# A change to a kernel

A Trainium2 kernel in raw Bass. Each change is traced through the code before it is run; then its result is given, and at the end why.

## The inputs

From the reference program:

~~~python
kernel_name = 'mk_adaln_d1_jaxref_r8_5cd684'
~~~

The reference program's inputs, by name, type and shape:

~~~text
L0_attn_x: float32 [2, 1024, 128]
L0_attn_local_qkv_w: float32 [128, 96]
L0_attn_sparse_qkv_w: float32 [128, 96]
L0_attn_memory_bank: float32 [64, 32]
L0_attn_memory_proj_w: float32 [128, 32]
L0_attn_mem_out_w: float32 [64, 32]
L0_attn_mem_out_b: float32 [32]
L0_attn_pred_in_w: float32 [128, 32]
L0_attn_pred_in_b: float32 [32]
L0_attn_pred1_w: float32 [32, 64]
L0_attn_pred1_b: float32 [64]
L0_attn_pred2_w: float32 [64, 32]
L0_attn_pred2_b: float32 [32]
L0_attn_warboss_w: float32 [128, 128]
L0_attn_warboss_b: float32 [128]
L0_ffn_gate_W: float32 [8, 128]
L0_ffn_w1_e: float32 [8, 128, 512]
L0_ffn_w3_e: float32 [8, 128, 512]
L0_ffn_w2_e: float32 [8, 512, 128]
L0_ffn_w1_s: float32 [8, 128, 64]
L0_ffn_w3_s: float32 [8, 128, 64]
L0_ffn_w2_s: float32 [8, 64, 128]
L0_c: float32 [2, 128]
L0_wmod: float32 [128, 768]
~~~

## The kernel

This version passes the check below. Parts that the changes do not touch are left out, as marked.

~~~python
import math
from contextlib import ExitStack
import concourse.bass as bass
from concourse import mybir
F32 = mybir.dt.float32
BF16 = mybir.dt.bfloat16
ALU = mybir.AluOpType
ACT = mybir.ActivationFunctionType
X = mybir.AxisListType.X
P = 128
NEG = -3.0e38
def normal_quantile(tail):
    low, high = 0.0, 8.0
    for _ in range(60):
        mid = (low + high) / 2
        low, high = (mid, high) if math.erfc(mid / math.sqrt(2)) / 2 > tail else (low, mid)
    return low
def build(nc, io):
    x_d, out_d = io["L0_attn_x"], io["out"]
    B, S, D = x_d.shape
    HD = io["L0_attn_memory_bank"].shape[1]
    MEM = io["L0_attn_memory_bank"].shape[0]
    E, _, F = io["L0_ffn_w1_e"].shape
    NS, _, FS = io["L0_ffn_w1_s"].shape
    NT = S // P
    TT = B * NT
    FC = F // P
    KTOP = max(1, int(S * 0.1))
    ROUNDS = (KTOP + 7) // 8
    SCALE = HD ** -0.5
    GRP = 512
    NG = S // GRP
    TG = GRP // P
    assert B == 2 and D == P and NS * FS == F and HD == 32 and MEM == 64 and E == NT
    ctx = ExitStack()
    with ctx:
        def sb(name, shape, dt=F32):
            return ctx.enter_context(nc.sbuf_tensor(name, shape, dt))
        def sem(name):
            return ctx.enter_context(nc.semaphore(name))
        ident = sb("ident", [P, P])
        ones = sb("ones", [P, P])
        earlier = sb("earlier", [P, E, E])
# ... lines 44 to 54 left out
        bank = sb("bank", [MEM, HD])
# ... lines 56 to 86 left out
        om = sb("om", [P, TT, HD + MEM])
        mstat = sb("mstat", [P, 3, TT])
        xhat = xh[:].rearrange("p s b d -> p (s b) d")
        qs = sb("qs", [P, B, 2, P])
        s_all = sb("s_all", [P, TT, S])
# ... lines 92 to 98 left out
        thr = sb("thr", [P, TT])
# ... lines 100 to 105 left out
        kwork = sb("kwork", [P, S])
        k8 = sb("k8", [P, 8])
        k16 = sb("k16", [P, 16])
        krank = sb("krank", [P, 16])
        kpick = sb("kpick", [P, 16])
# ... lines 111 to 119 left out
        kflag = sb("kflag", [1, 1], mybir.dt.int32)
        pool_tick = sb("pool_tick", [1, 1])
        tick = sb("tick", [1, 1])
        gabs = kwork[:, 0:S // 2].rearrange("p (k b d) -> p k b d", k=2, b=B)
        cs = sb("cs", [P, 2, P])
        csT = sb("csT", [P, 2, P])
        h2T = sb("h2T", [P, S])
        lg = sb("lg", [P, NT, E])
        g1 = sb("g1", [P, NT])
        cmp1, cmp2 = (kwork[:, h * S // 2:(h + 1) * S // 2].rearrange("p (t e j) -> p t e j", t=NT, e=E) for h in range(2))
        rank = sb("rank", [P, NT, E])
        gates = sb("gates", [P, NT, E])
# ... lines 132 to 140 left out
              sb("gu1", [P, FC, GRP])]
        acc = x_sb[:, 0:NT, :]
        pb = [ctx.enter_context(nc.psum_tensor(f"pb{n}", [P, 2, 512], F32)) for n in range(4)]
        def bank_of(n):
            return pb[n // 2][:, n % 2, :]
        names = """l_c l_x l_wmod l_small l_pool l_w0 l_w1 l_ws cst filled acc0 c_exp c_silu m_ps gb_raw gb_done
        tr_w tr_c fold_ps fold_c weights ln_st ln_sd
        a_xh a_tr a_hs a_pa a_qk a_gl a_pb a_ev mem_s mem_e mem_d
        qs0 b_qs b_sl b_sc b_nm b_se b_sn b_el b_tr b_ev b_pv b_rl b_no
        k_abs k_cnt k_up k_u k_th k_y k_m1 k_r k_m2 thr_r k_good k_sum k_flag k_slow0 k_slow1
        t_e t_p t_tr t_ev t_pv t_rs t_no t_cs t_ct t_cc t_xm t_x1 t_st
        h_st h_sd h_rs h_xh h_tr h_hs h_hi h_lo h_lg s_hi s_lo w_hi w_lo g_sub g_exp
        f_up f_sg f_gu f_dn f_ac o_add out_done dve_step""".split()
        q = {n: sem(n) for n in names}
        l_w = [q["l_w0"], q["l_w1"]]
        x_v = x_d.rearrange("b (t p) d -> p (b t) d", p=P)
        out_v = out_d.rearrange("b (t p) d -> p (b t) d", p=P)
        w1_d, w3_d, w2_d = io["L0_ffn_w1_e"], io["L0_ffn_w3_e"], io["L0_ffn_w2_e"]
        def column(a):
            return a.rearrange("(a b) -> a b", b=1)
# ... lines 161 to 173 left out
        SMALL_POOL = 16 * len(small[2::3])
        SMALL_REST = 16 * len(small) - SMALL_POOL
        def col(t, n):
            return t[:, n:n + 1] if isinstance(n, int) else t[:, bass.ds(n, 1)]
        turns = [(proj[:], HD), (predin[:], HD), (bank[:], HD), (memout[:], HD), (pred2[:], HD), (gateW[:], P)]
        block = ctx.enter_context(nc.Block())
# ... lines 180 to 187 left out
            def load_expert(e, s):
                for j, w in enumerate((w1_d, w3_d)):
                    sp.dma_start(w13[:, s, j, :], w[e]).then_inc(l_w[s], 16)
                sp.dma_start(w2[:, s, :, :], w2_d[e].rearrange("(c p) d -> p c d", p=P)).then_inc(l_w[s], 16)
# ... lines 192 to 212 left out
        def _(pool):
# ... lines 214 to 224 left out
            pool.iota(krank[:], pattern=[[-2, 16]], base=2 * (KTOP - 1) - S, channel_multiplier=0,
                      allow_small_or_imprecise_dtypes=True).then_inc(q["cst"], 1)
            pool.memset(gelu[:], 1.0).then_inc(q["filled"], 1)
            pool.memset(v[:], 1.0).then_inc(q["filled"], 1)
# ... lines 229 to 232 left out
            pool.wait_ge(q["gb_done"], 1)
            pool.tensor_scalar(g_sign, g_sign, -1.0, None, ALU.add).then_inc(q["gb_done"], 1)
            pool.wait_ge(q["gb_done"], 2)
            pool.tensor_tensor(g_abs, g_sign, gb, ALU.mult).then_inc(q["gb_done"], 1)
            pool.wait_ge(q["gb_done"], 3)
            pool.tensor_scalar(g_abs, g_abs, 0.25, None, ALU.max).then_inc(q["gb_done"], 1)
            pool.wait_ge(q["gb_done"], 4)
            pool.tensor_tensor(gb, g_abs, g_sign, ALU.mult).then_inc(q["gb_done"], 1)
            def split(n, slot):
                pool.tensor_copy(w13b[:, slot, 0, :, :], w13[:, slot, :, :]).then_inc(q["w_hi"], 1)
                pool.wait_ge(q["w_hi"], n)
                pool.tensor_tensor(w13b[:, slot, 1, :, :], w13[:, slot, :, :], w13b[:, slot, 0, :, :],
                                   ALU.subtract).then_inc(q["w_lo"], 1)
            pool.wait_ge(q["l_ws"], 48)
            pool.tensor_copy(w13sb[:, 0, :, :], w13s[:]).then_inc(q["s_hi"], 1)
            pool.wait_ge(q["s_hi"], 1)
            pool.tensor_tensor(w13sb[:, 1, :, :], w13s[:], w13sb[:, 0, :, :], ALU.subtract).then_inc(q["s_lo"], 1)
            for s in range(2):
                pool.wait_ge(l_w[s], 48)
# ... lines 252 to 262 left out
            def combined_slot(m, s):
                pool.wait_ge(q["t_ct"], m)
                pool.tensor_copy(cs[:, s, 0:HD + MEM], om[:, m - 1, :]).then_inc(q["t_cs"], 1)
            def sparse_tail(b):
                with pool.Fori(0, NT // 2) as i2:
                    for s in range(2):
                        combined_slot(i2 * 2 + (NT * b + s + 1), s)
            pool.wait_ge(q["b_no"], TT + 2)
            pool.memset(acc, 0.0).then_inc(q["acc0"], 1)
            pool.wait_ge(q["mem_d"], 1)
            def split_rest(b):
                with pool.Fori(1, E // 2) as e2:
# ... lines 275 to 291 left out
        def _(act):
# ... lines 293 to 299 left out
            act.wait_ge(q["l_c"], 16 * B)
            act.activation(sig[:, 0, :], cT[:], ACT.Exp, scale=-1.0).then_inc(q["c_exp"], 1)
            act.wait_ge(q["ln_st"], 1)
            act.activation(sdev[:], var[:], ACT.Sqrt).then_inc(q["ln_sd"], 1)
# ... lines 304 to 308 left out
            def first_h(n, s):
                act.wait_ge(q["a_tr"], n + 2)
                act.wait_ge(q["a_pb"], n)
                for b in range(B):
                    last = act.activation(hs[:, s, b, :], bank_of(s)[:, b * P:(b + 1) * P], ACT.Identity,
                                          scale=mcol[:, 1, b:b + 1], bias=mcol[:, 0, b:b + 1])
                last.then_inc(q["a_hs"], 1)
            def pair_out(i, n, s):
                act.wait_ge(q["a_pa"], n + 2)
                act.wait_ge(q["a_pb"], n + 1)
                pair = bank_of(2 + s).rearrange("p (k b d) -> p k b d", k=2, b=B)
                act.activation(gelu[0:2 * HD, :, :], pair[0:2 * HD, 1, :, :], ACT.Gelu, bias=bp[:, 0:1]).then_inc(q["a_gl"], 1)
                act.copy(qk_bt[:, :, i, :], pair[:, 0, :, :]).then_inc(q["a_qk"], 1)
            act.wait_ge(q["weights"], 1)
            act.wait_ge(q["filled"], 1)
            first_h(1, 0)
            with act.Fori(0, NT // 2 - 1) as i2:
                for s in range(2):
                    i = i2 * 2 + s
                    first_h(i + 2, 1 - s)
                    pair_out(i, i + 1, s)
            first_h(NT, 1)
            for s in range(2):
                pair_out(NT - 2 + s, NT - 1 + s, s)
            act.preload_act_table(ACT.Exp)
            act.wait_ge(q["mem_s"], 1)
            act.activation(om[:, :, HD:HD + MEM], om[:, :, HD:HD + MEM], ACT.Exp).then_inc(q["mem_e"], 1)
            def local_exp(i, b):
                n = i * 2 + (b + 1)
                act.wait_ge(q["b_nm"], n + 2)
                act.wait_ge(q["b_tr"], n)
                act.activation(el[:, b, :].rearrange("p (a c) -> p a c", a=2), pb[0][:, :, :], ACT.Exp, scale=SCALE,
                               bias=nml[:, b:b + 1]).then_inc(q["b_el"], 1)
            def turned_local(i, b):
                n = i * 2 + (b + 1)
                act.wait_ge(q["b_tr"], n + 2)
                act.wait_ge(q["b_pv"], n)
                act.copy(et[:, b, :, :].rearrange("p (a c) q -> p a (c q)", a=2), pb[2][:, :, :]).then_inc(q["b_ev"], 1)
            def spread(t):
                act.wait_ge(q["k_up"], t * 4 + 1)
                act.wait_ge(q["k_cnt"], t * 4 + 1)
                act.activation(ajunk[:, 0:S // 2], s_all[:, t, 0:S // 2], ACT.Abs, accum_out=kabs[:]).then_inc(q["k_abs"], 1)
            def count(t, r):
                act.wait_ge(q["k_up"], t * 4 + (r + 2))
                act.activation(ajunk[:], s_all[:, t, :], ACT.Sign, bias=col(kneg, t * 4 + r),
                               accum_out=col(kcount, t) if r == 3 else ksum[:]).then_inc(q["k_cnt"], 1)
            local_exp(0, 0)
            local_exp(0, 1)
            turned_local(0, 0)
            with act.Fori(1, NT) as i:
                act.wait_ge(q["b_sn"], i * 2 - 1)
                spread(i - 1)
                local_exp(i, 0)
                count(i - 1, 0)
                turned_local(i - 1, 1)
                count(i - 1, 1)
                local_exp(i, 1)
                count(i - 1, 2)
                turned_local(i, 0)
                count(i - 1, 3)
            turned_local(NT - 1, 1)
            act.wait_ge(q["b_sn"], TT)
            spread(NT - 1)
            for r in range(4):
                count(NT - 1, r)
            def sparse_exp(m, s):
                act.wait_ge(q["t_tr"], m)
                act.activation(el[:, s, :], s_all[:, m - 1, :], ACT.Exp, bias=col(snmax, m - 1)).then_inc(q["t_e"], 1)
            def turned_sparse(m, s):
                act.wait_ge(q["t_tr"], m + 2)
                act.wait_ge(q["t_pv"], m)
                act.copy(et[:, s, :, :].rearrange("p (a c) q -> p a (c q)", a=2), pb[2 - s][:, :, :]).then_inc(q["t_ev"], 1)
            def combined_copy(m, s):
                act.wait_ge(q["t_ct"], m + 2)
                act.wait_ge(q["t_xm"], m)
                act.copy(csT[:, s, :], bank_of(6 + s)[:, P:2 * P]).then_inc(q["t_cc"], 1)
            def stage(b, k, s, parts="tce"):
                m = k + (NT * b + 1)
                if "t" in parts:
                    turned_sparse(m, s)
                if "c" in parts:
                    combined_copy(m - 2, s)
                if "e" in parts:
                    sparse_exp(m + 2, s)
            def sparse_tail(b):
                stage(b, -2, 0, "e")
                stage(b, -1, 1, "e")
                stage(b, 0, 0, "te")
                stage(b, 1, 1, "te")
                with act.Fori(1, NT // 2 - 1) as i2:
                    for s in range(2):
                        stage(b, i2 * 2 + s, s)
                stage(b, NT - 2, 0, "tc")
                stage(b, NT - 1, 1, "tc")
                stage(b, NT, 0, "c")
                stage(b, NT + 1, 1, "c")
            def second_norm(b):
                act.wait_ge(q["h_st"], b + 1)
                act.activation(sdev[:, 0:NT], var[:, 0:NT], ACT.Sqrt).then_inc(q["h_sd"], 1)
                for g in range(NG):
                    act.wait_ge(q["h_tr"], NT * b + TG * (g + 1))
                    act.activation(h2T[:, g * GRP:(g + 1) * GRP], bank_of(g), ACT.Identity, scale=mcol[:, 3, b:b + 1],
                                   bias=mcol[:, 2, b:b + 1]).then_inc(q["h_hs"], 1)
                    act.activation(h2b[:, 0, g * GRP:(g + 1) * GRP], bank_of(g), ACT.Identity, scale=mcol[:, 3, b:b + 1],
                                   bias=mcol[:, 2, b:b + 1]).then_inc(q["h_hi"], 1)
                act.wait_ge(q["g_sub"], b + 1)
                act.activation(gates[:], lg[:], ACT.Exp).then_inc(q["g_exp"], 1)
                act.preload_act_table(ACT.Silu)
            def expert(place, t=None):
                for k in range(NG * FC):
                    n = place * (NG * FC) + (k + 1)
                    act.wait_ge(q["f_up"], n + 2)
                    act.wait_ge(q["f_gu"], n)
                    act.activation(silu[:, k % 2, :], bank_of(k % 2), ACT.Silu).then_inc(q["f_sg"], 1)
                    if t is not None:
                        if k == 0:
                            spread(t)
                        if k in (2, 4, 6, 7):
                            count(t, (2, 4, 6, 7).index(k))
            def experts(b):
                if b < B - 1:
                    expert(0, NT)
                    with act.Fori(1, E) as e:
                        expert(e, e + NT)
                    expert(E)
                else:
                    with act.Fori(0, E + 1) as e:
                        expert(e + (E + 1) * b)
# ... lines 437 to 444 left out
        def _(dve):
# ... lines 446 to 449 left out
            def step(ins):
                steps[0] += 1
                ins.then_inc(q["dve_step"], 1)
                dve.wait_ge(q["dve_step"], steps[0])
            def aggregate(t0, n, eps):
                st = stats[:, t0:t0 + n, :]
                step(dve.tensor_tensor(mean[:, 0:n], st[:, :, 1], st[:, :, 4], ALU.add))
                step(dve.tensor_tensor(lt[:, 0, 0:n], st[:, :, 1], st[:, :, 4], ALU.subtract))
                step(dve.tensor_tensor(lt[:, 1, 0:n], st[:, :, 2], st[:, :, 5], ALU.add))
                step(dve.tensor_tensor(lt[:, 0, 0:n], lt[:, 0, 0:n], lt[:, 0, 0:n], ALU.mult))
                step(dve.scalar_tensor_tensor(lt[:, 1, 0:n], lt[:, 0, 0:n], P / 4.0, lt[:, 1, 0:n], ALU.mult, ALU.add))
                step(dve.tensor_scalar(mean[:, 0:n], mean[:, 0:n], 0.5, None, ALU.mult))
                return dve.tensor_scalar(var[:, 0:n], lt[:, 1, 0:n], 1.0 / P, eps, ALU.mult, ALU.add)
# ... lines 463 to 473 left out
            step(last)
            aggregate(0, TT, 1e-5).then_inc(q["ln_st"], 1)
            dve.wait_ge(q["l_small"], SMALL_REST)
            dve.wait_ge(q["l_pool"], SMALL_POOL)
# ... lines 478 to 516 left out
            def normalise(i, n, s):
                dve.wait_ge(q["a_tr"], n)
                for b in range(B):
                    t = i + NT * b
                    last = dve.tensor_scalar(xh[:, s, b, :], x_sb[:, t, :], col(mean, t), col(rstd, t), ALU.subtract, ALU.mult)
                last.then_inc(q["a_xh"], 1)
            def rows_out(i, n, s):
                dve.wait_ge(q["a_pb"], n + 2)
                ps = pb[2 + s]
                dve.tensor_copy(v_bt[:, :, i, :, 0:HD], ps[:, :, 0:2 * HD].rearrange("p b (h c) -> p b h c", h=2)).then_inc(q["a_ev"], 1)
                dve.tensor_copy(om_bt[:, :, i, HD:HD + MEM], ps[:, :, 2 * HD:2 * HD + MEM]).then_inc(q["a_ev"], 1)
                dve.tensor_tensor(x1_bt[:, :, i, :], x_bt[:, :, i, :], ps[:, :, P:2 * P], ALU.add).then_inc(q["a_ev"], 1)
            dve.wait_ge(q["filled"], 2)
            step(dve.tensor_copy(tick[:], ones[0:1, 0:1]))
            for s in range(2):
                normalise(s, s + 1, s)
            with dve.Fori(0, NT // 2 - 1) as i2:
                for s in range(2):
                    i = i2 * 2 + s
                    normalise(i + 2, i + 3, s)
                    rows_out(i, i + 1, s)
            for s in range(2):
                rows_out(NT - 2 + s, NT - 1 + s, s)
            dve.wait_ge(q["a_ev"], 3 * NT + 6)
            mem = om[:, :, HD:HD + MEM]
            step(dve.tensor_reduce(mstat[:, 0, :], mem, X, ALU.max))
            dve.tensor_tensor(mem, mem, mstat[:, 0, :].unsqueeze(2).to_broadcast([P, TT, MEM]), ALU.subtract).then_inc(q["mem_s"], 1)
            dve.wait_ge(q["mem_e"], 1)
            step(dve.tensor_reduce(mstat[:, 1, :], mem, X, ALU.add))
            step(dve.reciprocal(mstat[:, 2, :], mstat[:, 1, :]))
            dve.tensor_tensor(mem, mem, mstat[:, 2, :].unsqueeze(2).to_broadcast([P, TT, MEM]), ALU.mult).then_inc(q["mem_d"], 1)
            def local_out(i, b):
                n = i * 2 + (b + 1)
                dve.wait_ge(q["b_pv"], n + 2)
                dve.reciprocal(rl[:, b:b + 1], bank_of(6 + b)[:, HD:HD + 1]).then_inc(q["b_rl"], 1)
                dve.wait_ge(q["b_rl"], n)
                dve.tensor_scalar(om[:, i + NT * b, 0:HD], bank_of(6 + b)[:, 0:HD], rl[:, b:b + 1], None,
                                  ALU.mult).then_inc(q["b_no"], 1)
            AIM = KTOP - 8
            Z = normal_quantile(AIM / S)
            SIGMA = math.sqrt(math.pi / 2) / (S // 2)
            MOVE = math.sqrt(2 * math.pi) * math.exp(Z * Z / 2) / S
            DAMP = (1.0, 0.8, 0.6)
            def guess(t):
                dve.wait_ge(q["k_abs"], t + 1)
                dve.tensor_scalar(kstep[:], kabs[:], -0.5 * MOVE * SIGMA, None, ALU.mult)
                dve.tensor_scalar(col(kneg, t * 4), kabs[:], -Z * SIGMA, None, ALU.mult).then_inc(q["k_up"], 1)
            def move(t, r):
                dve.wait_ge(q["k_cnt"], t * 4 + (r + 2))
                dve.wait_ge(q["k_up"], t * 4 + (r + 2))
                dve.tensor_scalar(kmove[:], ksum[:], float(S - 2 * AIM), kstep[:, 0:1], ALU.add, ALU.mult).then_inc(q["k_u"], 1)
                dve.wait_ge(q["k_u"], t * 3 + (r + 1))
                dve.scalar_tensor_tensor(col(kneg, t * 4 + (r + 1)), kmove[:], DAMP[r], col(kneg, t * 4 + r), ALU.mult,
                                         ALU.add).then_inc(q["k_up"], 1)
            def keep(t):
                dve.wait_ge(q["k_up"], t * 4 + 5)
                dve.tensor_scalar(kguess[:], col(kneg, t * 4 + 3), -1.0, None, ALU.mult).then_inc(q["k_th"], 1)
                dve.wait_ge(q["k_th"], t + 1)
                dve.scalar_tensor_tensor(kwork[:], s_all[:, t, :], kguess[:, 0:1], s_all[:, t, :], ALU.is_lt,
                                         ALU.mult).then_inc(q["k_y"], 1)
            def eight(t, half):
                dve.wait_ge(q["k_y" if half == 0 else "k_r"], t + 1)
                dve.memset(tick[:], 0.0)
                dve.max(k16[:, 8 * half:8 * half + 8], kwork[:]).then_inc(q["k_m1" if half == 0 else "k_m2"], 1)
            def strike(t):
                dve.wait_ge(q["k_m1"], t + 1)
                dve.memset(tick[:], 0.0)
                dve.match_replace(kwork[:], k16[:, 0:8], kwork[:], NEG).then_inc(q["k_r"], 1)
            def threshold(t):
                dve.wait_ge(q["k_cnt"], t * 4 + 5)
                dve.wait_ge(q["k_m2"], t + 1)
                dve.scalar_tensor_tensor(kpick[:], krank[:], col(kcount, t), k16[:], ALU.is_equal, ALU.mult,
                                         accum_out=col(thr, t)).then_inc(q["thr_r"], 1)
            def full_search(b):
                dve.wait_ge(q["thr_r"], NT * (b + 1) + 1)
                dve.tensor_scalar(kpick[:, 0:NT], thr[:, NT * b:NT * (b + 1)], 0.0, None, ALU.is_gt, ALU.add,
                                  accum_out=kfound[:]).then_inc(q["k_good"], 1)
                dve.wait_ge(q["k_sum"], b + 1)
                dve.tensor_scalar(kflag[:], bank_of(7)[0:1, 511:512], -1.0, float(S), ALU.mult, ALU.add).then_inc(q["k_flag"], 1)
                dve.wait_ge(q["k_flag"], b + 1)
                missing = dve.value_load(kflag[0:1, 0:1], min_val=0, max_val=S)
                slow, STEPS = q[f"k_slow{b}"], 2 * ROUNDS
                with dve.If(missing):
                    with dve.Fori(0, NT) as i:
                        dve.tensor_copy(kwork[:], s_all[:, i + NT * b, :]).then_inc(slow, 1)
                        for r in range(ROUNDS):
                            dve.wait_ge(slow, i * STEPS + (2 * r + 1))
                            dve.memset(tick[:], 0.0)
                            dve.max(k8[:], kwork[:]).then_inc(slow, 1)
                            dve.wait_ge(slow, i * STEPS + (2 * r + 2))
                            if r < ROUNDS - 1:
                                dve.memset(tick[:], 0.0)
                                dve.match_replace(kwork[:], k8[:], kwork[:], NEG).then_inc(slow, 1)
                            else:
                                last = (KTOP - 1) % 8
                                dve.tensor_copy(col(thr, i + NT * b), k8[:, last:last + 1])
                    dve.drain()
            def local_scores(i, b):
                n = i * 2 + (b + 1)
                dve.wait_ge(q["b_sl"], n)
                dve.wait_ge(q["b_el"], n)
                dve.tensor_scalar(junk[:].rearrange("p (a c) -> p a c", a=2), pb[0][:, :, :], -SCALE, None, ALU.mult,
                                  ALU.min, accum_out=nml[:, b:b + 1]).then_inc(q["b_nm"], 1)
            def sparse_scores(i, b):
                n = i * 2 + (b + 1)
                t = i + NT * b
                dve.wait_ge(q["b_sc"], n + 2)
                dve.tensor_scalar(s_all[:, t, :].rearrange("p (a c) -> p a c", a=2), pb[1][:, :, :], SCALE, None,
                                  ALU.mult, ALU.max, accum_out=col(smax, t)).then_inc(q["b_se"], 1)
                dve.wait_ge(q["b_se"], n + 1)
                dve.tensor_scalar(col(snmax, t), col(smax, t), -1.0, None, ALU.mult).then_inc(q["b_sn"], 1)
            def tile(i, guessed=True, kept=True):
                local_scores(i, 0)
                if guessed:
                    guess(i - 1)
                sparse_scores(i, 0)
                if guessed:
                    move(i - 1, 0)
                if kept:
                    keep(i - 2)
                    eight(i - 2, 0)
                if guessed:
                    local_out(i - 1, 0)
                local_scores(i, 1)
                if guessed:
                    move(i - 1, 1)
                sparse_scores(i, 1)
                if guessed:
                    move(i - 1, 2)
                if kept:
                    strike(i - 2)
                    eight(i - 2, 1)
                    threshold(i - 2)
                if guessed:
                    local_out(i - 1, 1)
            tile(0, False, False)
            tile(1, True, False)
            with dve.Fori(2, NT) as i:
                tile(i)
            guess(NT - 1)
            for r in range(3):
                if r == 0:
                    local_out(NT - 1, 0)
                move(NT - 1, r)
                if r == 0:
                    keep(NT - 2)
                    eight(NT - 2, 0)
                if r == 1:
                    strike(NT - 2)
                    eight(NT - 2, 1)
                    threshold(NT - 2)
                    local_out(NT - 1, 1)
            keep(NT - 1)
            eight(NT - 1, 0)
            strike(NT - 1)
            eight(NT - 1, 1)
            threshold(NT - 1)
            def sparse_mask(m, s):
                dve.wait_ge(q["t_e"], m + 2)
                dve.scalar_tensor_tensor(el[:, s, :], s_all[:, m - 1, :], col(thr, m - 1), el[:, s, :], ALU.is_ge,
                                         ALU.mult).then_inc(q["t_p"], 1)
            def sparse_out(m, s):
                dve.wait_ge(q["t_pv"], m + 2)
                dve.reciprocal(rs[:, s:s + 1], bank_of(6 + s)[:, HD:HD + 1]).then_inc(q["t_rs"], 1)
                dve.wait_ge(q["t_rs"], m)
                dve.wait_ge(q["t_ct"], m)
                dve.tensor_scalar(cs[:, s, HD + MEM:P], bank_of(6 + s)[:, 0:HD], rs[:, s:s + 1], None, ALU.mult).then_inc(q["t_no"], 1)
            def residual(m, s):
                dve.wait_ge(q["t_xm"], m + 2)
                dve.tensor_tensor(x1[:, m - 1, :], x1[:, m - 1, :], bank_of(6 + s)[:, 2 * P:3 * P], ALU.add).then_inc(q["t_x1"], 1)
                dve.wait_ge(q["t_x1"], m + 2)
                dve.bn_stats(stats[:, m - 1, :], x1[:, m - 1, :]).then_inc(q["t_st"], 1)
            def stage(b, k, s, parts="mor"):
                m = k + (NT * b + 1)
                if "m" in parts:
                    sparse_mask(m + 1, 1 - s)
                if "o" in parts:
                    sparse_out(m - 1, 1 - s)
                if "r" in parts:
                    residual(m - 2, s)
            def sparse_tail(b):
                stage(b, -1, 1, "m")
                stage(b, 0, 0, "m")
                stage(b, 1, 1, "mo")
                with dve.Fori(1, NT // 2 - 1) as i2:
                    for s in range(2):
                        stage(b, i2 * 2 + s, s)
                stage(b, NT - 2, 0)
                stage(b, NT - 1, 1, "or")
                stage(b, NT, 0, "or")
                stage(b, NT + 1, 1, "r")
            def second_norm(b):
                dve.wait_ge(q["t_st"], NT * (b + 1))
                aggregate(NT * b, NT, 1e-5).then_inc(q["h_st"], 1)
                dve.wait_ge(q["h_sd"], b + 1)
                dve.reciprocal(rstd[:, 0:NT], sdev[:, 0:NT]).then_inc(q["h_rs"], 1)
                dve.wait_ge(q["h_rs"], b + 1)
                for t in range(NT):
                    if t >= TG:
                        dve.wait_ge(q["h_tr"], NT * b + t - TG + 1)
                    dve.tensor_scalar(xhat[:, t % TG, :], x1[:, t + NT * b, :], mean[:, t:t + 1], rstd[:, t:t + 1],
                                      ALU.subtract, ALU.mult).then_inc(q["h_xh"], 1)
                for g in range(NG):
                    own = slice(g * GRP, (g + 1) * GRP)
                    dve.wait_ge(q["h_hi"], NG * b + g + 1)
                    dve.tensor_tensor(h2b[:, 1, own], h2T[:, own], h2b[:, 0, own], ALU.subtract).then_inc(q["h_lo"], 1)
                dve.wait_ge(q["h_lg"], b + 1)
                lps = bank_of(6)[:, 0:NT * E].rearrange("p (t e) -> p t e", e=E)
                step(dve.tensor_reduce(g1[:], lps, X, ALU.max))
                dve.tensor_tensor(lg[:], lps, g1[:].unsqueeze(2).to_broadcast([P, NT, E]), ALU.subtract).then_inc(q["g_sub"], 1)
            def softmax_gates(b):
                dve.wait_ge(q["g_exp"], b + 1)
                step(dve.tensor_reduce(g1[:], gates[:], X, ALU.add))
                step(dve.reciprocal(g1[:], g1[:]))
                step(dve.tensor_tensor(gates[:], gates[:], g1[:].unsqueeze(2).to_broadcast([P, NT, E]), ALU.mult))
            def compare_gates():
                mine = gates[:].unsqueeze(3).to_broadcast([P, NT, E, E])
                other = gates[:].unsqueeze(2).to_broadcast([P, NT, E, E])
                dve.tensor_tensor(cmp1, other, mine, ALU.is_gt)
                step(dve.tensor_tensor(cmp2, other, mine, ALU.is_equal))
            def break_ties():
                step(dve.tensor_tensor(cmp2.rearrange("p t e j -> p t (e j)"), cmp2.rearrange("p t e j -> p t (e j)"),
                                       earlier[:].rearrange("p e j -> p (e j)").unsqueeze(1).to_broadcast([P, NT, E * E]), ALU.mult))
            def rank_gates():
                step(dve.tensor_tensor(cmp1, cmp1, cmp2, ALU.add))
                step(dve.tensor_reduce(rank[:], cmp1, X, ALU.add))
            def select_gates():
                step(dve.tensor_scalar(rank[:], rank[:], 2.0, 0.5, ALU.is_lt, ALU.mult))
                step(dve.tensor_tensor(gates[:], gates[:], rank[:], ALU.mult))
            def chunk(place, k):
                n = place * (NG * FC) + (k + 1)
                dve.wait_ge(q["f_sg"], n + 2)
                dve.tensor_tensor(gu[k // FC][:, k % FC, :], silu[:, k % 2, :], bank_of(2 + k % 2), ALU.mult).then_inc(q["f_gu"], 1)
            def weigh(place, g, gate):
                dve.wait_ge(q["f_dn"], place * NG + (g + 3))
                dve.wait_ge(q["f_ac"], place * (NG * TG) + TG * (g + 1))
                for j in range(TG):
                    t = TG * g + j
                    dve.scalar_tensor_tensor(acc[:, t, :], bank_of(4 + g)[:, j * P:(j + 1) * P], gate(t), acc[:, t, :],
                                             ALU.mult, ALU.add).then_inc(q["f_ac"], 1)
            def experts(b):
                dve.wait_ge(q["acc0"], b + 1)
                place = (E + 1) * b
                gating = [lambda: softmax_gates(b), compare_gates, break_ties, rank_gates, select_gates]
                guesses = {1: guess, 3: lambda t: move(t, 0), 5: lambda t: move(t, 1), 7: lambda t: move(t, 2)}
                def up(place, t):
                    for k in range(NG * FC):
                        chunk(place, k)
                        if t is not None and k in guesses:
                            guesses[k](t)
                def down(place, gate, t):
                    if t is not None:
                        keep(t)
                        eight(t, 0)
                    weigh(place, 0, gate)
                    if t is not None:
                        strike(t)
                        eight(t, 1)
                        threshold(t)
                    weigh(place, 1, gate)
                for k in range(NG * FC):
                    chunk(place, k)
                    if 1 <= k <= len(gating):
                        gating[k - 1]()
                    if b < B - 1 and k in guesses:
                        guesses[k](NT)
                down(place, lambda t: 0.5 / NS, None)
                if b < B - 1:
                    with dve.Fori(0, E - 1) as e:
                        up(e + 1, e + (NT + 1))
                        down(e + 1, lambda t: gates[:, t, bass.ds(e, 1)], e + NT)
                    up(E, None)
                    down(E, lambda t: gates[:, t, E - 1:E], TT - 1)
                else:
                    with dve.Fori(0, E) as e:
                        up(e + (place + 1), None)
                        down(e + (place + 1), lambda t: gates[:, t, bass.ds(e, 1)], None)
                dve.wait_ge(q["f_ac"], (E + 1) * (b + 1) * (NG * TG) + 8)
                dve.wait_ge(q["gb_done"], 5)
                step(dve.tensor_tensor(acc, acc, gate_rows[:, 1, b, :].unsqueeze(1).to_broadcast([P, NT, P]), ALU.mult))
                own = x1[:, NT * b:NT * b + NT, :]
                dve.tensor_tensor(own, own, acc, ALU.add).then_inc(q["o_add"], 1)
            for b in range(B):
                full_search(b)
                sparse_tail(b)
                second_norm(b)
                experts(b)
        @block.tensor
        def _(pe):
            for name in ("a_tr", "a_pa", "a_pb", "b_sc", "b_tr", "b_pv", "t_tr", "t_pv", "t_ct", "t_xm",
                         "f_up", "f_dn"):
                pe.sem_inc(q[name], 2)
            def product(out, lhsT, rhs, start=True, stop=True):
                return pe.matmul(out, lhsT, rhs, start=start, stop=stop)
            pe.wait_ge(q["cst"], 4)
# ... lines 812 to 839 left out
            product(f1[:, 0:P], projT, ab[:, 0, :])
            product(f1[0:MEM, 2 * P:3 * P], bankT[:, 0:MEM], ab[:, 1, :]).then_inc(q["fold_ps"], 1)
            def transposed(n, s):
                pe.wait_ge(q["a_xh"], n + 2)
                pe.wait_ge(q["a_hs"], n)
                for b in range(B):
                    last = pe.transpose(bank_of(s)[:, b * P:(b + 1) * P], xh[:, s, b, :], ident[:])
                last.then_inc(q["a_tr"], 1)
            def projections(n, s):
                pe.wait_ge(q["a_hs"], n + 2)
                pe.wait_ge(q["a_qk"], n)
                pe.wait_ge(q["a_ev"], n * 3)
                both = hs[:, s, :, :].rearrange("p b d -> p (b d)")
                product(bank_of(2 + s)[0:2 * HD, 2 * P:4 * P], wp[:], both)
# ... lines 854 to 870 left out
            pe.wait_ge(q["a_qk"], NT + 2)
            pe.wait_ge(q["a_ev"], 3 * NT + 6)
            def local_scores(i, b):
                n = i * 2 + (b + 1)
                pe.wait_ge(q["b_qs"], n + 2)
                pe.wait_ge(q["b_el"], n + 1)
                for half in range(2):
                    keys = slice(NT * b + 4 * half, NT * b + 4 * half + 4)
                    last = product(pb[0][:, half, :], qs[:, b, 0, :], qk[:, keys, :])
                last.then_inc(q["b_sl"], 1)
            def sparse_scores(i, b):
                n = i * 2 + (b + 1)
                pe.wait_ge(q["b_se"], n)
                for half in range(2):
                    keys = slice(NT * b + 4 * half, NT * b + 4 * half + 4)
                    last = product(pb[1][:, half, :], qs[:, b, 1, :], qk[:, keys, :])
                last.then_inc(q["b_sc"], 1)
            def turn(banks, probs):
                for c in range(NT):
                    last = pe.transpose(banks[:, c // 4, (c % 4) * P:(c % 4 + 1) * P], probs[:, c * P:(c + 1) * P], ident[:])
                return last
            def weighted(out, slot, b, head):
                for c in range(NT):
                    last = product(out[:, 0:HD + 1], et[:, slot, c, :], v[:, NT * b + c, head, :], c == 0, c == NT - 1)
                return last
            def local_turn(i, b):
                n = i * 2 + (b + 1)
                pe.wait_ge(q["b_el"], n + 2)
                pe.wait_ge(q["b_ev"], n)
                turn(pb[2], el[:, b, :]).then_inc(q["b_tr"], 1)
            def local_product(i, b):
                n = i * 2 + (b + 1)
                pe.wait_ge(q["b_ev"], n + 1)
                pe.wait_ge(q["b_no"], n)
                weighted(bank_of(6 + b), b, b, 0).then_inc(q["b_pv"], 1)
            def tile(i, before=True, after=True):
                sparse_scores(i, 0)
                if before:
                    local_turn(i - 1, 1)
                    local_product(i - 1, 0)
                local_scores(i, 1)
                sparse_scores(i, 1)
                local_turn(i, 0)
                if before:
                    local_product(i - 1, 1)
                if after:
                    local_scores(i + 1, 0)
            local_scores(0, 0)
            tile(0, before=False)
            with pe.Fori(1, NT - 1) as i:
                tile(i)
            tile(NT - 1, after=False)
            local_turn(NT - 1, 1)
            for b in range(B):
                local_product(NT - 1, b)
            def stage(b, k, s, parts="tpc"):
                m = k + (NT * b + 1)
                if "t" in parts:
                    pe.wait_ge(q["t_p"], m + 2)
                    pe.wait_ge(q["t_ev"], m)
                    turn(pb[2 - s], el[:, s, :]).then_inc(q["t_tr"], 1)
                if "c" in parts:
                    pe.wait_ge(q["t_cs"], m)
                    pe.wait_ge(q["t_no"], m)
                    pe.transpose(bank_of(6 + s)[:, P:2 * P], cs[:, s, :], ident[:]).then_inc(q["t_ct"], 1)
                if "p" in parts:
                    pe.wait_ge(q["t_ev"], m + 1)
                    pe.wait_ge(q["t_x1"], m - 1)
                    weighted(bank_of(7 - s), 1 - s, b, 1).then_inc(q["t_pv"], 1)
                if "c" in parts:
                    pe.wait_ge(q["t_cc"], m)
                    product(bank_of(6 + s)[:, 2 * P:3 * P], csT[:, s, :], wcomb[:, b, :]).then_inc(q["t_xm"], 1)
            def rows_found(b):
                pe.wait_ge(q["k_good"], b + 1)
                pe.wait_ge(q["b_no"], TT + 2)
                product(bank_of(7)[0:1, 511:512], kfound[:], ones[:, 0:1]).then_inc(q["k_sum"], 1)
            def sparse_tail(b):
                stage(b, 0, 0, "t")
                stage(b, 1, 1, "tp")
                with pe.Fori(1, NT // 2) as i2:
                    for s in range(2):
                        stage(b, i2 * 2 + s, s)
                stage(b, NT, 0, "pc")
                stage(b, NT + 1, 1, "c")
            def second_norm(b):
                for t in range(NT):
                    pe.wait_ge(q["h_xh"], NT * b + t + 1)
                    pe.transpose(bank_of(t // TG)[:, t % TG * P:(t % TG + 1) * P], xhat[:, t % TG, :], ident[:]).then_inc(q["h_tr"], 1)
                for t in range(NT):
                    if t % TG == 0:
                        pe.wait_ge(q["h_hs"], NG * b + t // TG + 1)
                    last = product(bank_of(6)[:, t * E:(t + 1) * E], h2T[:, t * P:(t + 1) * P], gateWT[:])
                last.then_inc(q["h_lg"], 1)
            def expert(ex, up, down):
                for g in range(NG):
                    own = slice(g * GRP, (g + 1) * GRP)
                    for c in range(FC):
                        pe.wait_ge(q["f_gu"], ex * (NG * FC) + (FC * g + c + 1))
                        for j in range(2):
                            out = bank_of(2 * j + c % 2)
                            high, low = (up(part, j)[:, c * P:(c + 1) * P] for part in range(2))
                            product(out, high, h2b[:, 0, own], True, False)
                            product(out, high, h2b[:, 1, own], False, False)
                            last = product(out, low, h2b[:, 0, own], False, True)
                        last.then_inc(q["f_up"], 1)
                for g in range(NG):
                    pe.wait_ge(q["f_gu"], ex * (NG * FC) + (FC * (g + 1) + 2))
                    pe.wait_ge(q["f_ac"], ex * (NG * TG) + TG * (g + 1))
                    for j in range(TG):
                        for c in range(FC):
                            last = product(bank_of(4 + g)[:, j * P:(j + 1) * P], gu[g][:, c, j * P:(j + 1) * P], down[:, c, :],
                                           c == 0, c == FC - 1)
                    last.then_inc(q["f_dn"], 1)
            def experts(b):
                pe.wait_ge(q["h_lo"], NG * (b + 1))
                pe.wait_ge(q["s_lo"], 1)
                expert((E + 1) * b, lambda part, j: w13sb[:, part, j, :], w2s)
                with pe.Fori(0, E // 2) as e2:
                    for s in range(2):
                        pe.wait_ge(q["w_lo"], e2 * 2 + (E * b + s + 1))
                        expert(e2 * 2 + (s + (E + 1) * b + 1), lambda part, j: w13b[:, s, part, j, :], w2[:, s, :, :])
            for b in range(B):
                rows_found(b)
                if b > 0:
                    pe.wait_ge(q["f_ac"], (E + 1) * NG * TG + 8)
                sparse_tail(b)
                second_norm(b)
                experts(b)
_INS = ['L0_attn_x', 'L0_attn_local_qkv_w', 'L0_attn_sparse_qkv_w', 'L0_attn_memory_bank', 'L0_attn_memory_proj_w',
        'L0_attn_mem_out_w', 'L0_attn_mem_out_b', 'L0_attn_pred_in_w', 'L0_attn_pred_in_b', 'L0_attn_pred1_w',
        'L0_attn_pred1_b', 'L0_attn_pred2_w', 'L0_attn_pred2_b', 'L0_attn_warboss_w', 'L0_attn_warboss_b',
        'L0_ffn_gate_W', 'L0_ffn_w1_e', 'L0_ffn_w3_e', 'L0_ffn_w2_e', 'L0_ffn_w1_s', 'L0_ffn_w3_s', 'L0_ffn_w2_s',
        'L0_c', 'L0_wmod']
def kernel(**inputs):
    import numpy as _np
    import concourse.bacc as _bacc
    from concourse import mybir as _mybir
    from concourse.bass_utils import run_bass_kernel_spmd as _run
    nc = _bacc.Bacc("TRN2", target_bir_lowering=False, num_devices=1)
    arrays, io = {}, {}
    for name in _INS:
        a = _np.ascontiguousarray(inputs[name])
        arrays[f"in_{name}_dram"] = a
        io[name] = nc.dram_tensor(f"in_{name}_dram", a.shape, _mybir.dt.from_np(a.dtype), kind="ExternalInput").ap()
    io["out"] = nc.dram_tensor("out_0_dram", inputs["L0_attn_x"].shape, _mybir.dt.float32, kind="ExternalOutput").ap()
# ... lines 1016 to 1019 left out
~~~

## The check

Each version is built for the chip and then run in the instruction-level simulator with its race detector on. The run must end, and the outputs must be finite and agree with the reference within bounds. A version can fail by a data race, a semaphore race, a deadlock, NaN or inf, wrong values, a read of memory that it has not written, or a refusal by the build. The simulator fills memory that was never written with NaN and refuses most reads of bytes that still belong to an earlier tile.

## Change 1, to the kernel above

~~~diff
--- before.py
+++ after.py
@@ -147,7 +147,7 @@
         tr_w tr_c fold_ps fold_c weights ln_st ln_sd
         a_xh a_tr a_hs a_pa a_qk a_gl a_pb a_ev mem_s mem_e mem_d
         qs0 b_qs b_sl b_sc b_nm b_se b_sn b_el b_tr b_ev b_pv b_rl b_no
-        k_abs k_cnt k_up k_u k_th k_y k_m1 k_r k_m2 thr_r k_good k_sum k_flag k_slow0 k_slow1
+        k_abs k_cnt k_up k_u k_th k_y k_m1 k_r k_m2 thr_r k_good k_sum k_flag k_slow0 k_slow1 k_slow2
         t_e t_p t_tr t_ev t_pv t_rs t_no t_cs t_ct t_cc t_xm t_x1 t_st
         h_st h_sd h_rs h_xh h_tr h_hs h_hi h_lo h_lg s_hi s_lo w_hi w_lo g_sub g_exp
         f_up f_sg f_gu f_dn f_ac o_add out_done dve_step""".split()
@@ -331,8 +331,6 @@
             for s in range(2):
                 pair_out(NT - 2 + s, NT - 1 + s, s)
             act.preload_act_table(ACT.Exp)
-            act.wait_ge(q["mem_s"], 1)
-            act.activation(om[:, :, HD:HD + MEM], om[:, :, HD:HD + MEM], ACT.Exp).then_inc(q["mem_e"], 1)
             def local_exp(i, b):
                 n = i * 2 + (b + 1)
                 act.wait_ge(q["b_nm"], n + 2)
@@ -353,6 +351,8 @@
                 act.activation(ajunk[:], s_all[:, t, :], ACT.Sign, bias=col(kneg, t * 4 + r),
                                accum_out=col(kcount, t) if r == 3 else ksum[:]).then_inc(q["k_cnt"], 1)
             local_exp(0, 0)
+            act.wait_ge(q["mem_s"], 1)
+            act.activation(om[:, :, HD:HD + MEM], om[:, :, HD:HD + MEM], ACT.Exp).then_inc(q["mem_e"], 1)
             local_exp(0, 1)
             turned_local(0, 0)
             with act.Fori(1, NT) as i:
@@ -369,8 +369,6 @@
             turned_local(NT - 1, 1)
             act.wait_ge(q["b_sn"], TT)
             spread(NT - 1)
-            for r in range(4):
-                count(NT - 1, r)
             def sparse_exp(m, s):
                 act.wait_ge(q["t_tr"], m)
                 act.activation(el[:, s, :], s_all[:, m - 1, :], ACT.Exp, bias=col(snmax, m - 1)).then_inc(q["t_e"], 1)
@@ -392,9 +390,16 @@
                     sparse_exp(m + 2, s)
             def sparse_tail(b):
                 stage(b, -2, 0, "e")
+                if b == 0:
+                    count(NT - 1, 0)
                 stage(b, -1, 1, "e")
                 stage(b, 0, 0, "te")
+                if b == 0:
+                    count(NT - 1, 1)
                 stage(b, 1, 1, "te")
+                if b == 0:
+                    count(NT - 1, 2)
+                    count(NT - 1, 3)
                 with act.Fori(1, NT // 2 - 1) as i2:
                     for s in range(2):
                         stage(b, i2 * 2 + s, s)
@@ -537,14 +542,15 @@
                     rows_out(i, i + 1, s)
             for s in range(2):
                 rows_out(NT - 2 + s, NT - 1 + s, s)
-            dve.wait_ge(q["a_ev"], 3 * NT + 6)
             mem = om[:, :, HD:HD + MEM]
-            step(dve.tensor_reduce(mstat[:, 0, :], mem, X, ALU.max))
-            dve.tensor_tensor(mem, mem, mstat[:, 0, :].unsqueeze(2).to_broadcast([P, TT, MEM]), ALU.subtract).then_inc(q["mem_s"], 1)
-            dve.wait_ge(q["mem_e"], 1)
-            step(dve.tensor_reduce(mstat[:, 1, :], mem, X, ALU.add))
-            step(dve.reciprocal(mstat[:, 2, :], mstat[:, 1, :]))
-            dve.tensor_tensor(mem, mem, mstat[:, 2, :].unsqueeze(2).to_broadcast([P, TT, MEM]), ALU.mult).then_inc(q["mem_d"], 1)
+            def memory_shift():
+                step(dve.tensor_reduce(mstat[:, 0, :], mem, X, ALU.max))
+                dve.tensor_tensor(mem, mem, mstat[:, 0, :].unsqueeze(2).to_broadcast([P, TT, MEM]), ALU.subtract).then_inc(q["mem_s"], 1)
+            def memory_weights():
+                dve.wait_ge(q["mem_e"], 1)
+                step(dve.tensor_reduce(mstat[:, 1, :], mem, X, ALU.add))
+                step(dve.reciprocal(mstat[:, 2, :], mstat[:, 1, :]))
+                dve.tensor_tensor(mem, mem, mstat[:, 2, :].unsqueeze(2).to_broadcast([P, TT, MEM]), ALU.mult).then_inc(q["mem_d"], 1)
             def local_out(i, b):
                 n = i * 2 + (b + 1)
                 dve.wait_ge(q["b_pv"], n + 2)
@@ -587,18 +593,18 @@
                 dve.wait_ge(q["k_m2"], t + 1)
                 dve.scalar_tensor_tensor(kpick[:], krank[:], col(kcount, t), k16[:], ALU.is_equal, ALU.mult,
                                          accum_out=col(thr, t)).then_inc(q["thr_r"], 1)
-            def full_search(b):
-                dve.wait_ge(q["thr_r"], NT * (b + 1) + 1)
-                dve.tensor_scalar(kpick[:, 0:NT], thr[:, NT * b:NT * (b + 1)], 0.0, None, ALU.is_gt, ALU.add,
+            def full_search(n, first, count):
+                dve.wait_ge(q["thr_r"], first + count + 1)
+                dve.tensor_scalar(kpick[:, 0:count], thr[:, first:first + count], 0.0, None, ALU.is_gt, ALU.add,
                                   accum_out=kfound[:]).then_inc(q["k_good"], 1)
-                dve.wait_ge(q["k_sum"], b + 1)
-                dve.tensor_scalar(kflag[:], bank_of(7)[0:1, 511:512], -1.0, float(S), ALU.mult, ALU.add).then_inc(q["k_flag"], 1)
-                dve.wait_ge(q["k_flag"], b + 1)
+                dve.wait_ge(q["k_sum"], n + 1)
+                dve.tensor_scalar(kflag[:], bank_of(7)[0:1, 511:512], -1.0, float(P * count), ALU.mult, ALU.add).then_inc(q["k_flag"], 1)
+                dve.wait_ge(q["k_flag"], n + 1)
                 missing = dve.value_load(kflag[0:1, 0:1], min_val=0, max_val=S)
-                slow, STEPS = q[f"k_slow{b}"], 2 * ROUNDS
+                slow, STEPS = q[f"k_slow{n}"], 2 * ROUNDS
                 with dve.If(missing):
-                    with dve.Fori(0, NT) as i:
-                        dve.tensor_copy(kwork[:], s_all[:, i + NT * b, :]).then_inc(slow, 1)
+                    with dve.Fori(0, count) as i:
+                        dve.tensor_copy(kwork[:], s_all[:, i + first, :]).then_inc(slow, 1)
                         for r in range(ROUNDS):
                             dve.wait_ge(slow, i * STEPS + (2 * r + 1))
                             dve.memset(tick[:], 0.0)
@@ -609,7 +615,7 @@
                                 dve.match_replace(kwork[:], k8[:], kwork[:], NEG).then_inc(slow, 1)
                             else:
                                 last = (KTOP - 1) % 8
-                                dve.tensor_copy(col(thr, i + NT * b), k8[:, last:last + 1])
+                                dve.tensor_copy(col(thr, i + first), k8[:, last:last + 1])
                     dve.drain()
             def local_scores(i, b):
                 n = i * 2 + (b + 1)
@@ -625,52 +631,37 @@
                                   ALU.mult, ALU.max, accum_out=col(smax, t)).then_inc(q["b_se"], 1)
                 dve.wait_ge(q["b_se"], n + 1)
                 dve.tensor_scalar(col(snmax, t), col(smax, t), -1.0, None, ALU.mult).then_inc(q["b_sn"], 1)
-            def tile(i, guessed=True, kept=True):
+            def tile(i, kept=True):
                 local_scores(i, 0)
-                if guessed:
-                    guess(i - 1)
+                guess(i - 1)
                 sparse_scores(i, 0)
-                if guessed:
-                    move(i - 1, 0)
+                move(i - 1, 0)
                 if kept:
                     keep(i - 2)
                     eight(i - 2, 0)
-                if guessed:
-                    local_out(i - 1, 0)
+                local_out(i - 1, 0)
                 local_scores(i, 1)
-                if guessed:
-                    move(i - 1, 1)
+                move(i - 1, 1)
                 sparse_scores(i, 1)
-                if guessed:
-                    move(i - 1, 2)
+                move(i - 1, 2)
                 if kept:
                     strike(i - 2)
                     eight(i - 2, 1)
                     threshold(i - 2)
-                if guessed:
-                    local_out(i - 1, 1)
-            tile(0, False, False)
-            tile(1, True, False)
+                local_out(i - 1, 1)
+            dve.wait_ge(q["a_ev"], 3 * NT + 6)
+            local_scores(0, 0)
+            sparse_scores(0, 0)
+            memory_shift()
+            local_scores(0, 1)
+            sparse_scores(0, 1)
+            memory_weights()
+            tile(1, kept=False)
             with dve.Fori(2, NT) as i:
                 tile(i)
+            local_out(NT - 1, 0)
             guess(NT - 1)
-            for r in range(3):
-                if r == 0:
-                    local_out(NT - 1, 0)
-                move(NT - 1, r)
-                if r == 0:
-                    keep(NT - 2)
-                    eight(NT - 2, 0)
-                if r == 1:
-                    strike(NT - 2)
-                    eight(NT - 2, 1)
-                    threshold(NT - 2)
-                    local_out(NT - 1, 1)
-            keep(NT - 1)
-            eight(NT - 1, 0)
-            strike(NT - 1)
-            eight(NT - 1, 1)
-            threshold(NT - 1)
+            local_out(NT - 1, 1)
             def sparse_mask(m, s):
                 dve.wait_ge(q["t_e"], m + 2)
                 dve.scalar_tensor_tensor(el[:, s, :], s_all[:, m - 1, :], col(thr, m - 1), el[:, s, :], ALU.is_ge,
@@ -697,7 +688,23 @@
             def sparse_tail(b):
                 stage(b, -1, 1, "m")
                 stage(b, 0, 0, "m")
+                if b == 0:
+                    move(NT - 1, 0)
+                    keep(NT - 2)
+                    eight(NT - 2, 0)
                 stage(b, 1, 1, "mo")
+                if b == 0:
+                    move(NT - 1, 1)
+                    strike(NT - 2)
+                    eight(NT - 2, 1)
+                    threshold(NT - 2)
+                    move(NT - 1, 2)
+                    keep(NT - 1)
+                    eight(NT - 1, 0)
+                    strike(NT - 1)
+                    eight(NT - 1, 1)
+                    threshold(NT - 1)
+                    full_search(1, NT - 2, 2)
                 with dve.Fori(1, NT // 2 - 1) as i2:
                     for s in range(2):
                         stage(b, i2 * 2 + s, s)
@@ -797,7 +804,10 @@
                 own = x1[:, NT * b:NT * b + NT, :]
                 dve.tensor_tensor(own, own, acc, ALU.add).then_inc(q["o_add"], 1)
             for b in range(B):
-                full_search(b)
+                if b == 0:
+                    full_search(0, 0, NT - 2)
+                else:
+                    full_search(2, NT, NT)
                 sparse_tail(b)
                 second_norm(b)
                 experts(b)
@@ -940,13 +950,15 @@
                 if "c" in parts:
                     pe.wait_ge(q["t_cc"], m)
                     product(bank_of(6 + s)[:, 2 * P:3 * P], csT[:, s, :], wcomb[:, b, :]).then_inc(q["t_xm"], 1)
-            def rows_found(b):
-                pe.wait_ge(q["k_good"], b + 1)
+            def rows_found(n):
+                pe.wait_ge(q["k_good"], n + 1)
                 pe.wait_ge(q["b_no"], TT + 2)
                 product(bank_of(7)[0:1, 511:512], kfound[:], ones[:, 0:1]).then_inc(q["k_sum"], 1)
             def sparse_tail(b):
                 stage(b, 0, 0, "t")
                 stage(b, 1, 1, "tp")
+                if b == 0:
+                    rows_found(1)
                 with pe.Fori(1, NT // 2) as i2:
                     for s in range(2):
                         stage(b, i2 * 2 + s, s)
@@ -990,7 +1002,7 @@
                         pe.wait_ge(q["w_lo"], e2 * 2 + (E * b + s + 1))
                         expert(e2 * 2 + (s + (E + 1) * b + 1), lambda part, j: w13b[:, s, part, j, :], w2[:, s, :, :])
             for b in range(B):
-                rows_found(b)
+                rows_found(2 * b)
                 if b > 0:
                     pe.wait_ge(q["f_ac"], (E + 1) * NG * TG + 8)
                 sparse_tail(b)
~~~

### Trace

1. Hunks in order.
- Names: `k_slow2` added.
- ACT: the `mem_s` wait and the Exp over `om` move behind `local_exp(0, 0)`.
- ACT: `count(NT - 1, 0..3)` move from the local tail into `sparse_tail(0)`.
- DVE: the memory softmax is split into `memory_shift` and `memory_weights`, placed inside tile 0; the `a_ev` wait precedes tile 0.
- DVE: `full_search(n, first, count)` uses `thr`, `kpick`, `kfound`, `kflag`, bank 7 column 511 and `k_slow{n}`.
- DVE: `tile` loses a flag; the searches of tiles 6 and 7 move into `sparse_tail(0)`, ending with `full_search(1, NT - 2, 2)`.
- PE: `rows_found(n)`; `rows_found(1)` follows `stage(0, 1, 1, "tp")` for b=0; n becomes 0, 1, 2.

2. Sizes: S=1024, NT=8, TT=16, NG=2, TG=4. `k_slow2` is one more semaphore among roughly a hundred, below the 256 on the core, of which some are reserved. No buffer is added. `kpick[:, 0:count]` has count at most 8 of 16 columns.

3. Does the moved memory softmax deadlock? DVE `local_scores(0,0)` gives `b_nm`, and ACT `local_exp(0,0)` runs. DVE `sparse_scores(0,0)` needs only the first `b_sc`. `memory_shift` then raises `mem_s`, and ACT takes its Exp and raises `mem_e`. PE `local_scores(0,1)` waits `b_el` >= 3, met by `local_exp(0,0)`. DVE runs (0,1), then waits `mem_e`. No cycle.

4. Is `om` safe? `dve.wait_ge(q["a_ev"], 3 * NT + 6)` still precedes the max. ACT reads after `mem_s`, and DVE reads back after `mem_e`. `local_out` writes columns 0:HD only, disjoint from HD:HD+MEM. Pool still waits `mem_d` and `b_no` >= 18. The `step` calls keep their static order, outside loops.

5. End of the local phase. Loop trips i=2..7 run thresholds 0..5, and with the one initial credit `thr_r` is 7. ACT leaves the loop after `count(6,3)`, copies `turned_local(7,1)`, then runs `spread(7)` with `k_up` >= 29 and `k_cnt` >= 29, both met by tile 6. DVE `local_out(7,0)` and `local_out(7,1)` need PE products that depend on ACT turns and on earlier `local_out` calls; `guess(7)` needs `k_abs` >= 8 from `spread(7)`. Everything is met.

6. `full_search(0, 0, 6)`: waits `thr_r` >= 7, satisfied. PE `rows_found(0)` waits `k_good` >= 1 and `b_no` >= 18. The flag is 768 minus the found rows, matching `P * count`. The slow loop increments 1 + ROUNDS + (ROUNDS-1) = `STEPS` per trip, on its own semaphore. `kwork` is free, as `keep(6)` has not run. Correct.

7. Interleaving in `sparse_tail(0)`. ACT: exp(1), count(7,0) (`k_up` >= 30, from guess(7)), exp(2), turned 1, exp(3), count(7,1) (31, from move(7,0)), turned 2, exp(4), count(7,2) (32), count(7,3) (33). DVE: mask 1, mask 2, move(7,0) (`k_cnt` >= 30), keep(6), eight, mask 3 (`t_e` >= 5, from exp(3), ahead of count(7,1)), sparse_out(1), move(7,1), strike(6) and so on, move(7,2) (`k_cnt` >= 32, from count(7,2)), keep(7), threshold(7) (33). Each wait has its source ahead of any back dependency, so there is no deadlock.

8. Values: masks 1 to 3 use `thr` columns 0 to 2, already verified by search 0. Columns 6 and 7 are used only in later stages, after search 1. `kwork` keeps tile 6's values across mask 3, which touches `el` and `s_all`. `ajunk` is ACT's own write target, though its declaration is in a left-out part. `kfound` is rewritten for search 1 after DVE waited `k_sum` >= 1, so PE's read has finished.

9. PE `rows_found(1)` before its matmul: it writes bank 7 element 511 on partition 0 with start set. DVE's last bank-7 read was `local_out(7,1)`, covered by `b_no` >= 18. ACT has issued no `combined_copy` yet. No accumulation group is open in bank 7, since `stage(1,1,"tp")` filled bank 6. Clearing bits there harms nothing.

10. What orders the DVE read of bank 7 with PE's next write to bank 7? The read is `dve.tensor_scalar(kflag[:], bank_of(7)[0:1, 511:512], ...)`, after `k_sum` >= 2. PE goes on to `stage(0, 2, 0)`, m=3, without waiting `k_flag`. Its waits are:
- `t_p` >= 5: two credits plus masks 1, 2, 3. Mask 3 is in DVE `stage(1, 1, "mo")`, before `full_search(1)`.
- `t_ev` >= 3: turned 1, done before.
- `t_cs` >= 3: Pool's combined_slot(1), whose own wait is on `t_ct`, behind Pool's waits for `b_no` and `mem_d`.
- `t_no` >= 3: `sparse_out(1, 0)`, before `full_search(1)`.
- `t_cc` comes later, after the p part.
- p part: `t_ev` >= 4, from `turned_sparse(2, 1)`, which ACT runs before count(7,2), and `t_x1` >= 2, which is the initial credit, since `residual` waits m+2 after its own increment.

Then `weighted(bank_of(7), 1, b, 1)` writes bank 7 columns 0:33 on all partitions, quadrant 0 included. Every one of those waits can be met by events earlier than the kflag read.

11. Did the earlier placement have an order there? The kflag read preceded masks 1 and 2, so `t_p` >= 3 and 4 in PE's first stages came after it, and bank 7 was written only after those. The new placement loses that chain. The later `rows_found(2)` keeps it: search 2 precedes the masks of b=1.

12. Does the disjoint column save it? By bytes, column 511 and columns 0:33 do not meet. The Trainium skill's PSUM page says that a TensorE write and a VectorE read in one bank and quadrant collide even at different addresses, and that guarding must be by bank and quadrant. In time, PE has eight transposes and the `cs` transpose between the two, while DVE has one tiny read, so an actual overlap is unlikely; yet no semaphore orders them. The other bank reuses checked here (`t_x1`, `t_no`, `b_no`, `f_ac`) are guarded per bank.

13. Weighing: semaphore counts, liveness and values hold. The one finding is the unordered bank-7 pair, PE's `weighted` for tile 2 against DVE's kflag read in `full_search(1, ...)`. An ordering check at bank level would report it; one on bytes or on actual time would let it through. The forecast is a data race of the PSUM bank kind, with real doubt in favour of a pass.

Verdict before the run: it fails with a data race (chance of passing: 42 in 100).

### Result

The version failed with a data race.

~~~text
PsumBankConflict: PSUM bank conflict (core 0): PE WRITE(pb3) and the earlier DVE READ(pb3) both use PSUM bank 7, partitions 0-31, and nothing orders them: the earlier instruction is DVE instruction #333 and engine PE is only synchronized with DVE instructions through #332.
Prior Instruction I-1743 : DVE TensorScalarPtr wait:S[k_sum]>=2 out=[dt.int32@kflag_set:[[1, 1], [1, 1]]] in=[dt.float32@pb3_set+1023:[[1024, 1], [1, 1]], -1, 256] op0=AluOpType.mult reverse0=False op1=AluOpType.add reverse1=False apply_transpose=False is_tensor_scalar_addr=False is_scalar_tensor_tensor=False is_tensor_tensor_scan=False negate_second_output=False  update:S[k_flag]++1
Current Instruction I-3276 :  PE Matmult wait:S[t_x1]>=R[PE_tmp_3253] out=[dt.float32@pb3_set+512:[[1024, 128], [1, 33]]] in=[dt.float32@v_set+33:[[1056, 128], [1, 33]], dt.float32@et_set+1024:[[2048, 128], [1, 128]]] start_tensor_calc=True stop_tensor_calc=False tile_size=(128, 128) tile_position=(0, 0) 
~~~

## Trying a fix

Step 10 found this. I-1743 is the `kflag` read in `full_search(1, NT - 2, 2)`, DVE #333; I-3276 is PE's `weighted(bank_of(7), ...)`, which knows DVE only through #332. PE needs a wait for `k_flag` >= 2; after `rows_found(1)` it runs once, outside the loop.

~~~diff
--- before.py
+++ after.py
@@ -960,4 +960,5 @@
                 if b == 0:
                     rows_found(1)
+                    pe.wait_ge(q["k_flag"], 2)
                 with pe.Fori(1, NT // 2) as i2:
                     for s in range(2):
~~~

`k_flag` gets one increment per search, so 2 marks the end of the reported read. DVE reaches it with only `k_sum` from `rows_found(1)`, already issued, so the wait adds no cycle. The third increment needs `rows_found(2)`, which PE issues later. Searches 0 and 2 keep their order through `k_good` and the masks. The remaining risk is a hidden fault later in the tail, or in a left-out buffer such as `ajunk`. Chance of passing: 89 in 100.

The patched version passed the check.

The run confirms that the wait orders the pair and that no deadlock or later fault shows in the simulator; the patched version was not run on a chip. The patch cures the fault. It holds PE a little earlier than strictly needed: the tile 3 turn and the first `cs` transpose, which write other banks, now also wait for the flag read. The overlap of those with search 1's read is given up.

## Why change 1 failed

The deciding rule is that two engines are kept apart by PSUM bank and 32-partition quadrant, whatever the columns; the Trainium skill's PSUM page states it. Before the change, each flag read preceded the next masks in DVE order, so the `t_p` waits put it ahead of any sparse write to bank 7. On a chip an overlap would raise `PSUM_COLLISION` and could spoil the flag; whether the two accesses ever meet in time was not run.

The trace in hindsight. The forecast was right. Step 10 decided it, naming the exact pair and showing that each wait can be met without the flag read; steps 11 and 12 gave the lost order and the bank rule.

Step 9 is false where it says "DVE's last bank-7 read was `local_out(7,1)`": the last one before `rows_found(1)` is the `kflag` read of search 0. `k_good` >= 2 covers it, since DVE waits `k_flag` >= 1 before search 1.

Step 10's "initial credit" for `t_x1` rests on left-out lines, inferred from the wait of m+2. The credits of two behind its counts for `t_p`, `t_ev`, `t_cs` and `t_no` are not printed either. Step 8's `ajunk` also rests on a left-out declaration; the pass of the patched version shows no conflict there.

The first result settles step 13's doubt: between two engines in PSUM, the check orders by bank and 32-partition quadrant, not by bytes. It does not settle how rare the overlap guessed in step 12 would be.

To carry over. When a small PSUM result and its read move in among pipelined stages on another engine, check that the next access by another engine to any column of the same bank and quadrant is ordered after that read, by one wait or by a chain of waits that starts at the read's completion or later.
